# A change to a kernel

A Trainium2 kernel in raw Bass. Each change is traced through the code before it is run; then its result is given, and at the end why.

## The kernel

This version passes the check below. Parts that the changes do not touch are left out, as marked.

~~~python
from contextlib import ExitStack
import concourse.bass as bass
from concourse import mybir
ALU = mybir.AluOpType
ACT = mybir.ActivationFunctionType
AX = mybir.AxisListType
F32 = mybir.dt.float32
F32R = mybir.dt.float32r
BF16 = mybir.dt.bfloat16
I32 = mybir.dt.int32
U32 = mybir.dt.uint32
P = 128
B, L, D = 4, 2048, 512
T = B * L
DC = D // P
N_STATE, TAPS = 16, 4
PROJ = 3 * N_STATE
E, F, TOPK = 64, 256, 8
FC = F // P
GROUPS, TOP_GROUPS = 8, 4
GSIZE = E // GROUPS
ROUTED_SCALE = 2.5
# ... lines 23 to 25 left out
NB = T // P
TILES = T * TOPK // P + E
TABLE = (TILES // P + 1) * P
SUB = 4
WSLOTS = 4
UNROLL, SHORT = 8, 4
# ... lines 32 to 34 left out
def after(eng, sem, count):
    if not isinstance(count, int) or count > 0:
        eng.wait_ge(sem, count)
# ... lines 38 to 42 left out
def constants(nc, k):
    with ExitStack() as ctx:
        ahead_i = ctx.enter_context(nc.sbuf_tensor("ahead_i", [NB, NB], I32))
        ahead = ctx.enter_context(nc.sbuf_tensor("ahead", [NB, NB], F32))
# ... lines 47 to 111 left out
        def _(sp):
            sp.wait_ge(dve_made, 2)
            for b in range(B):
                sp.dma_start(k.wout[N_STATE * b:N_STATE * (b + 1), b, :], k.Wout).then_inc(loaded, 16)
                sp.dma_start(k.wout[B * N_STATE:B * N_STATE + 1, b, :], k.b_out.unsqueeze(0)).then_inc(loaded, 16)
            sp.dma_start(k.router_bias[:], k.b_router.partition_broadcast(P)).then_inc(loaded, 16)
            sp.dma_start(k.rows[T:T + P, :], zeros[:]).then_inc(stored, 16)
            sp.dma_start(k.out[T:T + P, :], zeros[:, 0:D]).then_inc(stored, 16)
            sp.wait_ge(loaded, 16 * (2 * B + 1))
            sp.wait_ge(stored, 32)
def ssm_inputs(nc, k):
    QT = 4
    QL = L // QT
    HB = 64
    with ExitStack() as ctx:
        def sb(name, shape, dt=F32):
            return ctx.enter_context(nc.sbuf_tensor(name, shape, dt))
        def ps(name, shape, dt=F32):
            return ctx.enter_context(nc.psum_tensor(name, shape, dt))
        def sem(name):
            return ctx.enter_context(nc.semaphore("a_" + name))
# ... lines 133 to 148 left out
        turned = [ps(f"a_turned{i}", [P, DC, P]) for i in range(4)]
        product = [ps(f"a_product{i}", [P, QL]) for i in range(2)]
        bias_ps = ps("a_bias_ps", [P, 1])
        w_loaded = sem("w_loaded")
# ... lines 153 to 172 left out
        def _(sp):
            sp.dma_start(win[:], k.Win.rearrange("(c p) n -> p c n", p=P)).then_inc(w_loaded, 16)
            sp.dma_start(taps[:], k.conv_w.rearrange("(c p) o t -> p c (o t)", p=P)).then_inc(w_loaded, 16)
            with nc.allow_non_contiguous_dma(reason="512 biases"):
                sp.dma_start(conv_b[:], k.conv_b.rearrange("(c p) -> p c", p=P)).then_inc(w_loaded, 16)
            for j in range(2):
                sp.dma_start(b_pair[0:N_STATE, j:j + 1], k.b_in[0:N_STATE].unsqueeze(1)).then_inc(w_loaded, 16)
            sp.dma_start(b_pair[N_STATE:PROJ, :], k.b_in[N_STATE:5 * N_STATE].rearrange("(n j) -> n j", j=2)) \
                .then_inc(w_loaded, 16)
# ... lines 182 to 189 left out
        def _(pool):
            def quarter(n):
                pool.wait_ge(var_ready, n + 1)
                nc.gpsimd.tensor_tensor(rstd[:], var_eps[:], k.nhalf[:], ALU.pow).then_inc(rstd_ready, 1)
# ... lines 194 to 196 left out
        def _(v):
            v.sem_inc(normed, SUB)
# ... lines 199 to 203 left out
            v.wait_ge(w_loaded, 16 * 6)
# ... lines 205 to 221 left out
            with v.Fori(0, B * QT) as n:
# ... lines 223 to 231 left out
                for s in range(SUB):
                    v.wait_ge(turned_done, SUB * n + s + 1)
                    nc.vector.tensor_scalar(xn[:, s, :], x_in[:, s, :], moments[:, s, 0:1], rstd[:, s:s + 1],
                                            ALU.subtract, ALU.mult).then_inc(normed, 1)
        @block.tensor
        def _(pe):
            pe.sem_inc(turned_done, SUB)
            pe.sem_inc(product_done, QT)
            pe.wait_ge(w_ready, 1)
            for c in range(DC):
                last = nc.tensor.matmul(bias_ps[0:PROJ, :], win48[:, c, :], conv_b[:, c:c + 1],
                                        start=(c == 0), stop=(c == DC - 1))
            last.then_inc(bias_summed, 1)
            def turn(b, q):
                for s in range(SUB):
# ... lines 247 to 249 left out
                    for c in range(DC):
                        last = nc.tensor.transpose(turned[s][:, c, :], xn[:, s, c * P:(c + 1) * P], k.ident[:])
                    last.then_inc(turned_done, 1)
            def project(b, q):
                pe.wait_ge(xnT_ready, NT * b + min(SUB * (q + 1) + 1, NT) + SUB)
                pe.wait_ge(proj_ready, QT * b + q + 1)
                for pair in range(2):
                    for c in range(DC):
                        at = QL * q + 2 * pair
                        last = nc.tensor.matmul(product[q % 2][:], wtap[:, pair, c, :], xnT[:, c, at:at + QL],
                                                start=(pair == 0 and c == 0), stop=(pair == 1 and c == DC - 1))
                last.then_inc(product_done, 1)
# ... lines 262 to 268 left out
        def _(act):
            act.sem_inc(xnT_ready, SUB)
            act.sem_inc(proj_ready, 2)
# ... lines 272 to 274 left out
            def keep_turned(b, q):
                act.wait_ge(product_done, QT * b + min(q + 2, QT))
                for s in range(SUB):
# ... lines 278 to 280 left out
                    nc.scalar.activation(xnT[:, :, at:at + P], turned[s][:], ACT.Identity).then_inc(xnT_ready, 1)
            def keep_product(b, q):
                act.wait_ge(product_done, QT * b + q + 1 + QT)
                if q == 0:
                    after(act, proj_stored, 32 * b)
                nc.scalar.activation(proj[:, QL * q:QL * (q + 1)], product[q % 2][:], ACT.Identity,
                                     bias=bias[:]).then_inc(proj_ready, 1)
            def batch(b):
# ... lines 289 to 294 left out
                nc.scalar.copy(proj[0:PROJ, L - 1:L], b48[:]).then_inc(last_set, 1)
# ... lines 296 to 299 left out
def scan_states(nc, k):
    R = B * N_STATE
    with ExitStack() as ctx:
        def sb(name, shape, dt=F32):
            return ctx.enter_context(nc.sbuf_tensor("s_" + name, shape, dt))
        def sem(name):
            return ctx.enter_context(nc.semaphore("s_" + name))
# ... lines 307 to 333 left out
        def _(sp):
            for b in range(B):
                sp.dma_start(a_log[N_STATE * b:N_STATE * (b + 1), :], k.A_log.unsqueeze(1)).then_inc(loaded, 16)
# ... lines 337 to 346 left out
        def _(pool):
            nc.gpsimd.memset(k.states[R:R + 1, :], 1.0)
            pool.wait_ge(loaded, 16 * 3 * B)
            nc.gpsimd.tensor_tensor(e_a[:], k.euler[0:R, :], a_log[:], ALU.pow).then_inc(exp_ready, 1)
# ... lines 351 to 368 left out
        def _(v):
# ... lines 370 to 380 left out
            nc.vector.reciprocal(scale_big[:], a_safe[:])
# ... lines 382 to 384 left out
            nc.vector.reciprocal(t4[:], t3[:])
# ... lines 386 to 390 left out
            nc.vector.scalar_tensor_tensor(out=t0[:], in0=delta, scalar=0.0, in1=t4[:], op0=ALU.max,
                                           op1=ALU.subtract).then_inc(softplus_ready, 1)
# ... lines 393 to 402 left out
            nc.vector.reciprocal(t3[:], t3[:])
# ... lines 404 to 417 left out
def token_tiles(nc, k):
    G = L // P
    R = B * N_STATE + 1
    with ExitStack() as ctx:
        def sb(name, shape, dt=F32):
            return ctx.enter_context(nc.sbuf_tensor("t_" + name, shape, dt))
        def ps(name, shape, dt=F32):
            return ctx.enter_context(nc.psum_tensor("t_" + name, shape, dt))
# ... lines 426 to 432 stand in the diff
        x1 = sb("x1", [P, 2, SUB, D])
        stats = sb("stats", [P, SUB, 6])
        moments = sb("moments", [P, SUB, 2])
        var_eps = sb("var_eps", [P, SUB])
        rstd = sb("rstd", [P, SUB])
# ... lines 438 to 447 stand in the diff
        hi4 = sb("hi4", [P, SUB, GROUPS, 4])
        lo4 = sb("lo4", [P, SUB, GROUPS, 4])
# ... lines 450 to 463 left out
        masked = sb("masked", [P, SUB, E])
        top = sb("top", [P, SUB, TOPK])
# ... lines 466 to 471 stand in the diff
        ps_y = ps("ps_y", [P, D])
        ps_x = ps("ps_x", [P, DC, P])
        ps_r = ps("ps_r", [P, SUB, E])
        ps_h = ps("ps_h", [P, FC, P])
        ps_gu = [ps(f"ps_gu{i}", [P, 2, F]) for i in range(2)]
        ps_o = ps("ps_o", [P, D])
        ps_count = ps("ps_count", [E, SUB, P])
        w_loaded = sem("w_loaded")
# ... lines 480 to 484 left out
        rstd_ready = sem("rstd_ready")
        shift_ready = sem("shift_ready")
# ... lines 487 to 500 stand in the diff
        chosen_ready = sem("chosen_ready")
        weights_ready = sem("weights_ready")
        weights_stored = sem("weights_stored")
# ... lines 504 to 508 left out
        rows = k.rows[0:T, :].rearrange("(b j p) d -> b j p d", j=G, p=P)
        out = k.out[0:T, :].rearrange("(b j p) d -> b j p d", j=G, p=P)
        def walk(eng, step):
            def pair(n, first, last):
                for half in range(2):
                    g = 2 * n + half
                    behind = half if first else 2
                    ahead = 1 - half if last else 2
                    for s in range(SUB):
                        step(g, half, s, behind, ahead)
            pair(0, True, False)
            pair(1, False, False)
            with eng.Fori(2, G // 2 - 1) as n:
                pair(n, False, False)
            pair(G // 2 - 1, False, True)
        @block.sync
        def _(sp):
            for j, w in enumerate((k.ws_gate, k.ws_up)):
                sp.dma_start(w_gu[:, j, :, :], w.rearrange("(p c) f -> p c f", c=DC)).then_inc(w_loaded, 16)
            sp.dma_start(w_down[:], k.ws_down.rearrange("(p c) d -> p c d", c=FC)).then_inc(w_loaded, 16)
            sp.dma_start(w_r[:], k.w_router.rearrange("(p c) e -> p c e", c=DC)).then_inc(w_loaded, 16)
# ... lines 530 to 532 left out
            def store_xn(g, half, s):
                sp.wait_ge(normed, SUB * g + s + 1)
                sp.dma_start(rows[s, g, :, 0:D], xn[:, half, s, :]).then_inc(xn_stored[half], 16)
            def store_weights(g):
                sp.wait_ge(weights_ready, g + 1)
                for s in range(SUB):
                    sp.dma_start(rows[s, g, :, D:ROW], weights[:, s, :]).then_inc(weights_stored, 16)
# ... lines 540 to 545 left out
            def store_out(g, s):
                sp.wait_ge(out_made, SUB * g + s + 2)
                sp.dma_start(out[s, g], y_out[:, s, :]).then_inc(out_stored[s], 16)
            def step(g, half, s, behind, ahead):
                if ahead >= 2:
                    load_x(g + 2, s)
# ... lines 552 to 561 stand in the diff
                    store_counts(g - 2, half)
            for g in range(2):
                for s in range(SUB):
                    load_x(g, s)
# ... lines 566 to 572 stand in the diff
            for half, g in enumerate((G - 2, G - 1)):
                store_counts(g, half)
            for half in range(2):
                sp.wait_ge(counts_stored[half], 16 * G // 2)
            load_ranks(SUB * (G - 2), NB)
            for g in (G - 2, G - 1):
                store_weights(g)
            for s in range(SUB):
                sp.wait_ge(out_stored[s], 16 * G)
            for half in range(2):
                sp.wait_ge(xn_stored[half], 16 * SUB * G // 2)
            sp.wait_ge(weights_stored, 16 * SUB * G)
            sp.wait_ge(ranks_loaded, 32)
        @block.gpsimd
        def _(pool):
            def deviation(g):
# ... lines 589 to 599 stand in the diff
            pe.sem_inc(gu_done, 2)
            pe.sem_inc(ht_done, 2)
            pe.sem_inc(o_done, 2)
            def ssm_out(g, half, s):
                if s == 0:
                    pe.wait_ge(chs_ready, g + 1)
                pe.wait_ge(x1_made, SUB * g + s + SUB)
                nc.tensor.matmul(ps_y[:], chs[:, half, :], k.wout[:, s, :], start=True, stop=True).then_inc(y_done, 1)
# ... lines 608 to 625 stand in the diff
                pe.wait_ge(xT_ready, i + 2)
                pe.wait_ge(scored, i + 1)
                for c in range(DC):
                    last = nc.tensor.matmul(ps_r[:, s, :], xT[:, s % 2, c, :],
                                            w_r[:, c, :], start=(c == 0), stop=(c == DC - 1))
# ... lines 631 to 646 stand in the diff
                last.then_inc(ht_done, 1)
            def count(g, half):
                pe.wait_ge(chosen_ready, g + 1)
                after(pe, counts_kept, g)
                for s in range(SUB):
                    if s > 0:
                        previous = chosen[:, half, s - 1, :]
                    elif not isinstance(g, int) or g > 0:
                        previous = chosen[:, 1 - half, SUB - 1, :]
                    else:
                        previous = None
                    last = nc.tensor.matmul(ps_count[:, s, :], chosen[:, half, s, :], k.tri[:], start=True,
                                            stop=previous is None)
                    if previous is not None:
                        last = nc.tensor.matmul(ps_count[:, s, :], previous, k.neg_tri[:], start=False, stop=True)
                last.then_inc(counted, 1)
            def step(g, half, s, behind, ahead):
                if s < 2 and ahead >= 1:
# ... lines 665 to 668 left out
                elif ahead >= 1:
                    after_this = (g + 1, 1 - half, 0)
                else:
# ... lines 672 to 685 stand in the diff
            for s in range(SUB):
# ... lines 687 to 700 stand in the diff
            def normalize(g, half, s):
                if s == 0:
                    act.wait_ge(shift_ready, g + 1)
                    after(act, xn_stored[half], 8 * SUB * (g - half))
                act.wait_ge(xt_done, SUB * g + s + 1)
                nc.scalar.activation(xn[:, half, s, :], x1[:, half, s, :], ACT.Identity, bias=shift[:, s:s + 1],
                                     scale=rstd[:, s:s + 1]).then_inc(normed, 1)
            def keep_x(g, s):
                i = SUB * g + s
# ... lines 710 to 715 stand in the diff
                act.wait_ge(h_made, i + 1)
                nc.scalar.activation(sig[:, s % 2, :], ps_gu[s % 2][:, 0, :], ACT.Sigmoid).then_inc(sig_ready, 1)
            def score(g, half, s):
                i = SUB * g + s
                act.wait_ge(r_done, i + 1)
                if s == 0:
                    after(act, weights_ready, g - 1)
                nc.scalar.activation(scores[:, half, s, :], ps_r[:, s, :], ACT.Sigmoid).then_inc(scored, 1)
            def keep_h(g, s):
# ... lines 725 to 740 stand in the diff
                    copy_states(g + 2, half)
                if s >= 2 and ahead >= 1:
                    for t in (2 * s - 4, 2 * s - 3):
                        normalize(g + 1, 1 - half, t)
                if s < SUB - 1:
# ... lines 746 to 751 stand in the diff
                elif ahead >= 1:
                    score(g + 1, 1 - half, 0)
            for g in range(2):
                copy_states(g, g)
            for s in range(SUB):
# ... lines 757 to 762 stand in the diff
                keep_counts(G - 2 + half, half)
        @block.vector
        def _(v):
# ... lines 766 to 771 stand in the diff
                v.wait_ge(x_loaded[s], 16 * g + 16)
                nc.vector.tensor_tensor(x1[:, half, s, :], x_in[:, s, :], ps_y[:], ALU.add).then_inc(x1_made, 1)
            def spread(g, half, tiles):
# ... lines 775 to 781 left out
                v.drain()
                nc.vector.tensor_scalar(var_eps[:], moments[:, :, 1], LN_EPS, None, ALU.add).then_inc(var_ready, 1)
            def shifts(g):
# ... lines 785 to 790 stand in the diff
                nc.vector.tensor_tensor(silu[:, s % 2, :], sig[:, s % 2, :], ps_gu[s % 2][:, 0, :], ALU.mult)
                v.drain()
                v.wait_ge(ht_done, i + 1)
                nc.vector.tensor_tensor(h[:, s % 2, :], silu[:, s % 2, :], ps_gu[s % 2][:, 1, :],
                                        ALU.mult).then_inc(h_made, 1)
            def finish(g, half, s):
                i = SUB * g + s
                v.wait_ge(o_done, i + 3)
                after(v, out_stored[s], 16 * g)
                nc.vector.tensor_tensor(y_out[:, s, :], x1[:, half, s, :], ps_o[:], ALU.add).then_inc(out_made, 1)
            def group_scores(g, half):
                v.wait_ge(scored, SUB * (g + 1) + SUB)
                nc.vector.tensor_tensor(biased[:], scores[:, half], k.router_bias[:].unsqueeze(1).to_broadcast(
                    [P, SUB, E]), ALU.add)
                v.drain()
                b4 = biased[:].rearrange("p s (g e) -> p (s g) e", e=GSIZE)
                flat = lambda a: a[:].rearrange("p s g e -> p (s g) e")
                nc.vector.tensor_tensor(flat(hi4), b4[:, :, 0:4], b4[:, :, 4:8], ALU.max)
                nc.vector.tensor_tensor(flat(lo4), b4[:, :, 0:4], b4[:, :, 4:8], ALU.min)
                v.drain()
                nc.vector.tensor_tensor(flat(hi2), flat(hi4)[:, :, 0:2], flat(hi4)[:, :, 2:4], ALU.max)
                nc.vector.tensor_tensor(flat(mid2), flat(hi4)[:, :, 0:2], flat(hi4)[:, :, 2:4], ALU.min)
                nc.vector.tensor_tensor(flat(lo2), flat(lo4)[:, :, 0:2], flat(lo4)[:, :, 2:4], ALU.max)
                v.drain()
                nc.vector.tensor_tensor(flat(lo2), flat(lo2), flat(mid2), ALU.max)
                nc.vector.tensor_tensor(hi1[:], hi2[:, :, :, 0], hi2[:, :, :, 1], ALU.max)
                nc.vector.tensor_tensor(mid1[:], hi2[:, :, :, 0], hi2[:, :, :, 1], ALU.min)
                v.drain()
                nc.vector.tensor_tensor(lo1[:], lo2[:, :, :, 0], lo2[:, :, :, 1], ALU.max)
                v.drain()
# ... lines 821 to 827 stand in the diff
                v.drain()
                fourth = gsorted[:, :, TOP_GROUPS - 1:TOP_GROUPS].to_broadcast([P, SUB, GROUPS])
                nc.vector.tensor_tensor(g_above[:], gscore[:], fourth, ALU.is_gt)
# ... lines 831 to 836 stand in the diff
                                                 ALU.mult, ALU.add)
                v.drain()
                nc.vector.scalar_tensor_tensor(out=g_tied[:], in0=g_rank[:], scalar=float(TOP_GROUPS), in1=g_tied[:],
                                               op0=ALU.is_le, op1=ALU.mult)
                v.drain()
                nc.vector.tensor_tensor(g_open[:], g_above[:], g_tied[:], ALU.add)
            def choose(g, half):
                v.drain()
                nc.vector.tensor_tensor(
                    masked[:].rearrange("p s (g e) -> p (s g) e", e=GSIZE),
                    biased[:].rearrange("p s (g e) -> p (s g) e", e=GSIZE),
                    g_open[:].rearrange("p s g -> p (s g)").unsqueeze(2).to_broadcast([P, SUB * GROUPS, GSIZE]),
                    ALU.mult)
                v.drain()
                for s in range(SUB):
                    nc.vector.max(top[:, s, :], masked[:, s, :])
                v.drain()
                for s in range(SUB):
# ... lines 855 to 909 stand in the diff
        def sb(name, shape, dt=F32):
            return ctx.enter_context(nc.sbuf_tensor("q_" + name, shape, dt))
# ... lines 912 to 916 left out
        last = sb("last", [P, 1])
        this = sb("this", [P, Q])
        before = sb("before", [P, Q])
# ... lines 920 to 941 left out
        def ps(name, shape):
            return ctx.enter_context(nc.psum_tensor("q_" + name, shape, F32))
# ... lines 944 to 959 left out
        def _(v):
# ... lines 961 to 972 left out
            nc.vector.tensor_scalar(last[:], upto[:, E - 1:E], -1.0, None, ALU.add)
            nc.vector.tensor_scalar(before[:], k.tile_f[:], -1.0, None, ALU.add)
            v.drain()
            nc.vector.tensor_scalar(this[:], k.tile_f[:], last[:], None, ALU.min)
            nc.vector.tensor_scalar(before[:], before[:], last[:], None, ALU.min)
            nc.vector.tensor_scalar(alive[:], k.tile_f[:], last[:], None, ALU.is_le)
            nc.vector.tensor_scalar(this_row[:], k.tile_row[0:E, :], last[0:E, :], None, ALU.min)
# ... lines 980 to 982 left out
            nc.vector.tensor_tensor(begins[:], ends[:], ps_turned[:, 1, 0:1], ALU.subtract)
# ... lines 984 to 989 left out
            nc.vector.tensor_copy(begins_row[:], begins[:].to_broadcast([E, P])).then_inc(begins_made, 1)
# ... lines 991 to 994 left out
            for q in range(Q):
                for j, (tile, what, of) in enumerate(((this, expert, ones), (this, order, used),
# ... lines 997 to 999 left out
            nc.vector.tensor_tensor(order_of[:], order_of[:], used[:], ALU.subtract)
# ... lines 1001 to 1012 left out
            nc.vector.tensor_tensor(first[:], first[:], k.tile_f[:], ALU.subtract)
# ... lines 1014 to 1027 left out
            for i, (at, to) in enumerate(((0, 512), (512, TABLE))):
# ... lines 1029 to 1031 left out
                nc.vector.tensor_tensor(k.rank[:, at:to], k.rank_row[:, at:to], ps_first[i][:, 0:to - at], ALU.subtract)
        @block.tensor
        def _(pe):
            totals = k.ranks[:, :, P - 1]
            nc.tensor.matmul(ps_total[:], k.left[:], totals, start=True, stop=True).then_inc(totalled, 1)
            nc.tensor.matmul(ps_base[:], totals, k.ahead[:], start=True, stop=True).then_inc(totalled, 1)
# ... lines 1038 to 1043 left out
            for i, (at, to) in enumerate(((0, 512), (512, TABLE))):
# ... lines 1045 to 1049 left out
        def _(sp):
# ... lines 1051 to 1053 left out
            sp.dma_start(k.tiles[:], k.table.rearrange("t f -> (t f)").unsqueeze(0)).then_inc(stored, 16)
            sp.wait_ge(stored, 32)
def expert_tiles(nc, k):
    XS, YS = 8, 8
    AHEAD_FIND, AHEAD_IDS, AHEAD_X = 12, 7, 5
    AHEAD_W, WS = 6, 4
    RETIRE = 3
    with ExitStack() as ctx:
        def sb(name, shape, dt=F32):
            return ctx.enter_context(nc.sbuf_tensor("e_" + name, shape, dt))
        def ps(name, shape, dt=F32):
            return ctx.enter_context(nc.psum_tensor("e_" + name, shape, dt))
        def sem(name):
            return ctx.enter_context(nc.semaphore("e_" + name))
        W = 2 * DC * F + FC * D
        DOWN = 2 * DC * F
# ... lines 1070 to 1076 left out
        xT_high = sb("xT_high", [P, 2, DC, P], F32R)
        xT_low = sb("xT_low", [P, 2, DC, P], F32R)
        silu = sb("silu", [P, 2, F])
        h = sb("h", [P, 2, F])
        hT_high = sb("hT_high", [P, 2, FC, P], F32R)
        hT_low = sb("hT_low", [P, 2, FC, P], F32R)
        y = sb("y", [P, YS, D])
# ... lines 1084 to 1088 left out
        ps_x = ps("ps_x", [P, DC, P])
        ps_gu = [ps(f"ps_gu{i}", [P, 2, F]) for i in range(2)]
        ps_h = ps("ps_h", [P, FC, P])
        ps_find = [ps(f"ps_find{i}", [P, 2, P + 2]) for i in range(2)]
        ps_y = [ps(f"ps_y{i}", [P, D]) for i in range(2)]
        w_loaded = [sem(f"w_loaded{i}") for i in range(WS)]
        marked = sem("marked")
        found = sem("found")
        picked = sem("picked")
# ... lines 1098 to 1107 left out
        w_high_ready = [sem(f"w_high_ready{part}") for part in range(2)]
        w_low_ready = [sem(f"w_low_ready{part}") for part in range(2)]
        xT_high_ready = sem("xT_high_ready")
        xT_low_ready = sem("xT_low_ready")
        weight_ready = sem("weight_ready")
        gu_done = sem("gu_done")
# ... lines 1114 to 1116 left out
        hT_high_ready = sem("hT_high_ready")
        hT_low_ready = sem("hT_low_ready")
# ... lines 1119 to 1129 left out
        def short_walk(eng, step):
            for i in range(UNROLL):
                step(i, i % SHORT, lambda ahead, i=i: (i + ahead) % UNROLL)
            with eng.Fori(UNROLL // SHORT, (TILES - UNROLL) // SHORT) as n:
                even = eng.snap((n & 1) * SHORT, min_val=0, max_val=SHORT)
                odd = eng.snap(SHORT - even, min_val=0, max_val=SHORT)
                for s in range(SHORT):
                    step(SHORT * n + s, s,
                         lambda ahead, s=s: ((even, odd)[(s + ahead) // SHORT % 2] + (s + ahead) % SHORT))
# ... lines 1139 to 1163 left out
        def _(sp):
            words = Words(sp)
            def load_weights(i, s):
# ... lines 1167 to 1170 left out
                sp.wait_ge(w_low_ready[1], entry(sp, i, 2, TILES + 2))
                sp.sem_inc(sp_begun, 1)
                for at, w in ((0, k.we_gate), (DC * F, k.we_up), (DOWN, k.we_down)):
                    sp.dma_start(w_raw[:, bass.ds(half, 1), at:at + DC * F],
                                 w[bass.ds(e, 1)].rearrange("o (p c) f -> p o (c f)", p=P),
                                 cond=words.is_new(s)).then_inc(w_loaded[s % WS], 16)
            def retire(i, s):
                sp.wait_ge(added[s % YS], 16 // YS * (i - s % YS) + 16)
                sp.sem_inc(retired, 1)
# ... lines 1180 to 1184 left out
            sp.sem_inc(retired, 1)
# ... lines 1186 to 1191 left out
        def _(pool):
            def gather(i, s):
# ... lines 1194 to 1196 left out
                pool.sem_inc(pool_begun, 1)
                pool.indirect_dma_start(x[:, s % XS, :], None, k.rows, bass.IndirectOffsetOnAxis(x_ids[:, s:s + 1], 0)) \
                    .then_inc(gathered[s % XS], 16)
            def add(i, s):
# ... lines 1201 to 1203 left out
                pool.sem_inc(pool_begun, 1)
# ... lines 1205 to 1219 left out
        def _(pe):
            words = Words(pe)
            def turn_x(i, s):
# ... lines 1223 to 1225 left out
                for c in range(DC):
                    last = nc.tensor.transpose(ps_x[:, c, :], chunks[:, c, :], k.ident[:])
                last.then_inc(xt_done, 1)
# ... lines 1229 to 1231 left out
            def find(i, experts):
                pe.wait_ge(marked, i + SHORT)
                after(pe, picked, i)
                for t, e in enumerate(experts):
                    last = nc.tensor.matmul(ps_find[t // 2][:, t % 2, :], past[:, t, :],
                                            k.ranks[:, bass.ds(e, 1), :].rearrange("j o t -> j (o t)"), start=True,
                                            stop=True)
                    if t % 2 == 1:
                        last.then_inc(found, 2)
            def gate_up(i, s):
                place = words.place(s)
                high, low = (w[:, bass.ds(place, 1), 0:DOWN].rearrange("p o (j c f) -> p c (o j) f", j=2, c=DC)
                             for w in (w_high, w_low))
                pe.wait_ge(w_low_ready[0], i + 1)
                pe.wait_ge(xT_high_ready, i + 1)
                after(pe, h_made, i - 1)
                n = 0
                for x, w in ((xT_high, high), (xT_high, low), (xT_low, high)):
                    if x is xT_low:
                        pe.wait_ge(xT_low_ready, i + 1)
                    for c in range(DC):
                        last = nc.tensor.matmul(ps_gu[s % 2][:], x[:, s % 2, c, :], w[:, c], start=(n == 0),
                                                stop=(n == 3 * DC - 1))
                        n += 1
                last.then_inc(gu_done, 1)
            def down(i, s):
                place = words.place(s)
                high, low = (w[:, bass.ds(place, 1), DOWN:W].rearrange("p o (c d) -> p c (o d)", c=FC)
                             for w in (w_high, w_low))
                pe.wait_ge(w_low_ready[1], i + 2)
                pe.wait_ge(hT_high_ready, i + 1)
                after(pe, y_made, i - 1)
                n = 0
                for x, w in ((hT_high, high), (hT_high, low), (hT_low, high)):
                    if x is hT_low:
                        pe.wait_ge(hT_low_ready, i + 1)
                    for c in range(FC):
                        last = nc.tensor.matmul(ps_y[s % 2][:], x[:, s % 2, c, :], w[:, c], start=(n == 0),
                                                stop=(n == 3 * FC - 1))
                        n += 1
                last.then_inc(y_done, 1)
            def turn_h(i, s):
                pe.wait_ge(h_made, i + 1)
                after(pe, hT_low_ready, i)
                chunks = h[:, s % 2, :].rearrange("p (q c) -> p c q", c=FC)
                for c in range(FC):
                    last = nc.tensor.transpose(ps_h[:, c, :], chunks[:, c, :], k.ident[:])
                last.then_inc(ht_done, 1)
# ... lines 1280 to 1306 left out
        def _(act):
            words = Words(act)
            def split_high(i, s, part):
                if part == 0:
                    act.wait_ge(w_loaded[s % WS], 48 // WS * (i - s % WS) + 48)
# ... lines 1312 to 1314 left out
                act.sem_inc(act_begun, 1)
                split_weights(act, words, s, lambda half, place: nc.scalar.copy(
                    w_high[:, bass.ds(place, 1), PARTS[part]], w_raw[:, bass.ds(half, 1), PARTS[part]]))
                act.drain().then_inc(w_high_ready[part], 1)
            def keep_x(i, s, slot):
# ... lines 1320 to 1322 left out
                nc.scalar.copy(xT_high[:, s % 2], ps_x[:]).then_inc(xT_high_ready, 1)
# ... lines 1324 to 1329 left out
            def activate(i, s):
                act.wait_ge(gu_done, i + 1)
                after(act, h_made, i - 1)
                nc.scalar.activation(silu[:, s % 2, :], ps_gu[s % 2][:, 0, :], ACT.Silu).then_inc(silu_ready, 1)
            def keep_h(i, s):
                act.wait_ge(ht_done, i + 1)
                after(act, y_done, i - 1)
                nc.scalar.copy(hT_high[:, s % 2], ps_h[:]).then_inc(hT_high_ready, 1)
# ... lines 1338 to 1365 left out
        def _(v):
# ... lines 1367 to 1374 left out
            def keep_low(i, s):
                v.wait_ge(xT_high_ready, i + 1)
                after(v, gu_done, i - 1)
                nc.vector.tensor_tensor(xT_low[:, s % 2], ps_x[:], xT_high[:, s % 2].bitcast(F32),
                                        ALU.subtract).then_inc(xT_low_ready, 1)
            def keep_h_low(i, s):
                v.wait_ge(hT_high_ready, i + 1)
                after(v, y_done, i - 1)
                nc.vector.tensor_tensor(hT_low[:, s % 2], ps_h[:], hT_high[:, s % 2].bitcast(F32),
                                        ALU.subtract).then_inc(hT_low_ready, 1)
# ... lines 1385 to 1442 left out
def program(nc, x, conv_w, conv_b, Win, b_in, Wout, b_out, A_log, w_router, b_router,
            we_gate, we_up, we_down, ws_gate, ws_up, ws_down, out):
    with ExitStack() as ctx:
        def sb(name, shape, dt=F32):
            return ctx.enter_context(nc.sbuf_tensor(name, shape, dt))
# ... lines 1448 to 1476 left out
        with ExitStack() as early:
            def sb(name, shape, dt=F32):
                return early.enter_context(nc.sbuf_tensor(name, shape, dt))
# ... lines 1480 to 1516 left out
~~~

## The check

Each version is built for the chip and then run in the instruction-level simulator with its race detector on. The run must end, and the outputs must be finite and agree with the reference within bounds. A version can fail by a data race, a semaphore race, a deadlock, NaN or inf, wrong values, a read of memory that it has not written, or a refusal by the build. The simulator fills memory that was never written with NaN and refuses most reads of bytes that still belong to an earlier tile.

## Change 1, to the kernel above

~~~diff
--- before.py
+++ after.py
@@ -426,7 +426,11 @@
         def sem(name):
             return ctx.enter_context(nc.semaphore("t_" + name))
         w_gu = sb("w_gu", [P, 2, DC, F])
+        w_gu_high = sb("w_gu_high", [P, 2, DC, F], F32R)
+        w_gu_low = sb("w_gu_low", [P, 2, DC, F], F32R)
         w_down = sb("w_down", [P, FC, D])
+        w_down_high = sb("w_down_high", [P, FC, D], F32R)
+        w_down_low = sb("w_down_low", [P, FC, D], F32R)
         w_r = sb("w_r", [P, DC, E])
         x_in = sb("x_in", [P, SUB, D])
         chs = sb("chs", [R, 2, P])
@@ -438,10 +442,13 @@
         shift = sb("shift", [P, SUB])
         xn = sb("xn", [P, 2, SUB, D])
         xT = sb("xT", [P, 2, DC, P])
+        xT_high = sb("xT_high", [P, 2, DC, P], F32R)
+        xT_low = sb("xT_low", [P, 2, DC, P], F32R)
         sig = sb("sig", [P, 2, F])
         silu = sb("silu", [P, 2, F])
         h = sb("h", [P, 2, F])
-        hT = sb("hT", [P, 2, FC, P])
+        hT_high = sb("hT_high", [P, 2, FC, P], F32R)
+        hT_low = sb("hT_low", [P, 2, FC, P], F32R)
         y_out = sb("y_out", [P, SUB, D])
         scores = sb("scores", [P, 2, SUB, E])
         biased = sb("biased", [P, SUB, E])
@@ -466,6 +473,7 @@
         struck = sb("struck", [P, SUB, E])
         chosen = sb("chosen", [P, 2, SUB, E], BF16)
         picked = sb("picked", [P, SUB, E])
+        partial = sb("partial", [P, SUB, E // 2])
         total = sb("total", [P, SUB])
         weights = sb("weights", [P, SUB, E])
         counts = sb("counts", [E, 2, SUB, P], BF16)
@@ -487,14 +495,19 @@
         normed = sem("normed")
         xn_stored = [sem(f"xn_stored{i}") for i in range(2)]
         xt_done = sem("xt_done")
+        w_high_ready = sem("w_high_ready")
+        w_low_ready = sem("w_low_ready")
         xT_ready = sem("xT_ready")
+        xT_high_ready = sem("xT_high_ready")
+        xT_low_ready = sem("xT_low_ready")
         r_done = sem("r_done")
         scored = sem("scored")
         gu_done = sem("gu_done")
         sig_ready = sem("sig_ready")
         h_made = sem("h_made")
         ht_done = sem("ht_done")
-        hT_ready = sem("hT_ready")
+        hT_high_ready = sem("hT_high_ready")
+        hT_low_ready = sem("hT_low_ready")
         o_done = sem("o_done")
         out_made = sem("out_made")
         out_stored = [sem(f"out_stored{i}") for i in range(SUB)]
@@ -552,10 +565,10 @@
                 if ahead >= 1 and s >= 2:
                     for t in (2 * s - 4, 2 * s - 3):
                         store_xn(g + 1, 1 - half, t)
-                if s > 0:
-                    store_out(g, s - 1)
+                if s >= 2:
+                    store_out(g, s - 2)
                 elif behind >= 1:
-                    store_out(g - 1, SUB - 1)
+                    store_out(g - 1, s + 2)
                 if s == 0 and behind >= 2:
                     store_weights(g - 2)
                 if s == 2 and behind >= 2:
@@ -566,7 +579,8 @@
             for s in range(SUB):
                 store_xn(0, 0, s)
             walk(sp, step)
-            store_out(G - 1, SUB - 1)
+            for s in (SUB - 2, SUB - 1):
+                store_out(G - 1, s)
             for half in range(2):
                 sp.wait_ge(counts_stored[half], 16 * (G // 2 - 1))
             load_ranks(0, SUB * (G - 2))
@@ -589,11 +603,31 @@
                 pool.wait_ge(var_ready, g + 1)
                 after(pool, normed, SUB * g)
                 nc.gpsimd.tensor_tensor(rstd[:], var_eps[:], k.nhalf[:], ALU.pow).then_inc(rstd_ready, 1)
+            def weigh(g, half):
+                pool.wait_ge(chosen_ready, g + 1)
+                nc.gpsimd.tensor_tensor(picked[:], scores[:, half], chosen[:, half], ALU.mult)
+                pool.drain()
+                nc.gpsimd.tensor_tensor(partial[:], picked[:, :, 0:E // 2], picked[:, :, E // 2:E], ALU.add)
+                pool.drain()
+                width = E // 4
+                while width >= 1:
+                    nc.gpsimd.tensor_tensor(partial[:, :, 0:width], partial[:, :, 0:width],
+                                            partial[:, :, width:2 * width], ALU.add)
+                    pool.drain()
+                    width //= 2
+                nc.gpsimd.tensor_scalar(total[:], partial[:, :, 0], 1e-20, 1.0 / ROUTED_SCALE, ALU.add, ALU.mult)
+                pool.drain()
+                after(pool, weights_stored, 16 * SUB * g)
+                nc.gpsimd.tensor_tensor(weights[:], picked[:], total[:].unsqueeze(2).to_broadcast([P, SUB, E]),
+                                        ALU.divide).then_inc(weights_ready, 1)
             def step(g, half, s, behind, ahead):
                 if s == 1 and ahead >= 1:
                     deviation(g + 1)
+                if s == SUB - 1 and behind >= 1:
+                    weigh(g - 1, 1 - half)
             deviation(0)
             walk(pool, step)
+            weigh(G - 1, 1)
         @block.tensor
         def _(pe):
             pe.sem_inc(xt_done, 2 * SUB)
@@ -608,18 +642,23 @@
             def turn_x(g, half, s):
                 i = SUB * g + s
                 pe.wait_ge(normed, i + 1)
-                pe.wait_ge(xT_ready, i + 1)
+                pe.wait_ge(xT_low_ready, i + 1)
                 chunks = xn[:, half, s, :].rearrange("p (q c) -> p c q", c=DC)
                 for c in range(DC):
                     last = nc.tensor.transpose(ps_x[:, c, :], chunks[:, c, :], k.ident[:])
                 last.then_inc(xt_done, 1)
-            def gate_up(g, s):
+            def gate_up(g, s, turned):
                 i = SUB * g + s
-                pe.wait_ge(xT_ready, i + 2)
+                pe.wait_ge(xT_high_ready, i + 2)
                 pe.wait_ge(h_made, i + 1)
-                for c in range(DC):
-                    last = nc.tensor.matmul(ps_gu[s % 2][:], xT[:, s % 2, c, :], w_gu[:, :, c, :],
-                                            start=(c == 0), stop=(c == DC - 1))
+                for j, (x, w) in enumerate(((xT_high, w_gu_high), (xT_high, w_gu_low), (xT_low, w_gu_high))):
+                    if x is xT_low:
+                        if turned:
+                            turn_h(*turned)
+                        pe.wait_ge(xT_low_ready, i + 2)
+                    for c in range(DC):
+                        last = nc.tensor.matmul(ps_gu[s % 2][:], x[:, s % 2, c, :], w[:, :, c, :],
+                                                start=(j == 0 and c == 0), stop=(j == 2 and c == DC - 1))
                 last.then_inc(gu_done, 1)
             def route(g, s):
                 i = SUB * g + s
@@ -631,16 +670,19 @@
                 last.then_inc(r_done, 1)
             def down(g, s):
                 i = SUB * g + s
-                pe.wait_ge(hT_ready, i + 2)
+                pe.wait_ge(hT_high_ready, i + 2)
                 pe.wait_ge(out_made, i + 1)
-                for c in range(FC):
-                    last = nc.tensor.matmul(ps_o[:], hT[:, s % 2, c, :], w_down[:, c, :],
-                                            start=(c == 0), stop=(c == FC - 1))
+                for j, (x, w) in enumerate(((hT_high, w_down_high), (hT_high, w_down_low), (hT_low, w_down_high))):
+                    if x is hT_low:
+                        pe.wait_ge(hT_low_ready, i + 2)
+                    for c in range(FC):
+                        last = nc.tensor.matmul(ps_o[:], x[:, s % 2, c, :], w[:, c, :],
+                                                start=(j == 0 and c == 0), stop=(j == 2 and c == FC - 1))
                 last.then_inc(o_done, 1)
             def turn_h(g, s):
                 i = SUB * g + s
                 pe.wait_ge(h_made, i + 3)
-                pe.wait_ge(hT_ready, i + 1)
+                pe.wait_ge(hT_low_ready, i + 1)
                 chunks = h[:, s % 2, :].rearrange("p (q c) -> p c q", c=FC)
                 for c in range(FC):
                     last = nc.tensor.transpose(ps_h[:, c, :], chunks[:, c, :], k.ident[:])
@@ -672,14 +714,17 @@
                     after_this = None
                 if after_this:
                     turn_x(*after_this)
-                gate_up(g, s)
+                if s > 0:
+                    previous = (g, s - 1)
+                elif behind >= 1:
+                    previous = (g - 1, SUB - 1)
+                else:
+                    previous = None
+                gate_up(g, s, previous)
                 if after_this:
                     route(after_this[0], after_this[2])
-                if s > 0:
-                    down(g, s - 1)
-                elif behind >= 1:
-                    down(g - 1, SUB - 1)
-                turn_h(g, s)
+                if previous:
+                    down(*previous)
                 if s == SUB - 1 and behind >= 1:
                     count(g - 1, 1 - half)
             pe.wait_ge(w_loaded, 16 * 4)
@@ -687,14 +732,17 @@
                 ssm_out(0, 0, s)
             turn_x(0, 0, 0)
             route(0, 0)
+            pe.wait_ge(w_low_ready, 2)
             walk(pe, step)
+            turn_h(G - 1, SUB - 1)
             down(G - 1, SUB - 1)
             count(G - 1, 1)
         @block.scalar
         def _(act):
             act.sem_inc(xT_ready, 1)
+            act.sem_inc(xT_high_ready, 1)
             act.sem_inc(scored, SUB)
-            act.sem_inc(hT_ready, 1)
+            act.sem_inc(hT_high_ready, 1)
             def copy_states(g, half):
                 after(act, y_done, SUB * (g - 1))
                 nc.scalar.copy(chs[:, half, :], k.states[:, bass.ds(P * g, P)]).then_inc(chs_ready, 1)
@@ -710,6 +758,7 @@
                 act.wait_ge(xt_done, i + 1 + 2 * SUB)
                 act.wait_ge(gu_done, i + 1)
                 nc.scalar.copy(xT[:, s % 2], ps_x[:]).then_inc(xT_ready, 1)
+                nc.scalar.copy(xT_high[:, s % 2], ps_x[:]).then_inc(xT_high_ready, 1)
             def sigmoid(g, s):
                 i = SUB * g + s
                 act.wait_ge(gu_done, i + 3)
@@ -725,16 +774,12 @@
                 i = SUB * g + s
                 act.wait_ge(ht_done, i + 3)
                 act.wait_ge(o_done, i + 1)
-                nc.scalar.copy(hT[:, s % 2], ps_h[:]).then_inc(hT_ready, 1)
+                nc.scalar.copy(hT_high[:, s % 2], ps_h[:]).then_inc(hT_high_ready, 1)
             def keep_counts(g, half):
                 act.wait_ge(counted, g + 1)
                 after(act, counts_stored[half], 8 * (g - half))
                 nc.scalar.copy(counts[:, half], ps_count[:]).then_inc(counts_kept, 1)
             def step(g, half, s, behind, ahead):
-                if s > 0:
-                    keep_h(g, s - 1)
-                elif behind >= 1:
-                    keep_h(g - 1, SUB - 1)
                 if s == 1 and behind >= 2:
                     keep_counts(g - 2, half)
                 if s == 1 and ahead >= 2:
@@ -746,6 +791,10 @@
                     keep_x(g, s + 1)
                 elif ahead >= 1:
                     keep_x(g + 1, 0)
+                if s > 0:
+                    keep_h(g, s - 1)
+                elif behind >= 1:
+                    keep_h(g - 1, SUB - 1)
                 sigmoid(g, s)
                 if s < SUB - 1:
                     score(g, half, s + 1)
@@ -757,6 +806,9 @@
                 normalize(0, 0, s)
             keep_x(0, 0)
             score(0, 0, 0)
+            act.wait_ge(w_loaded, 16 * 4)
+            nc.scalar.copy(w_gu_high[:], w_gu[:]).then_inc(w_high_ready, 1)
+            nc.scalar.copy(w_down_high[:], w_down[:]).then_inc(w_high_ready, 1)
             walk(act, step)
             keep_h(G - 1, SUB - 1)
             for half in range(2):
@@ -766,6 +818,8 @@
             v.sem_inc(x1_made, SUB)
             v.sem_inc(h_made, 2)
             v.sem_inc(out_made, 1)
+            v.sem_inc(xT_low_ready, 1)
+            v.sem_inc(hT_low_ready, 1)
             nc.vector.memset(ones8[:], 1.0)
             def residual(g, half, s):
                 v.wait_ge(y_done, SUB * g + s + 1)
@@ -785,6 +839,18 @@
                 v.wait_ge(rstd_ready, g + 1)
                 nc.vector.scalar_tensor_tensor(out=shift[:], in0=moments[:, :, 0], scalar=-1.0, in1=rstd[:],
                                                op0=ALU.mult, op1=ALU.mult).then_inc(shift_ready, 1)
+            def keep_low(g, s):
+                i = SUB * g + s
+                v.wait_ge(xT_high_ready, i + 2)
+                v.wait_ge(gu_done, i + 1)
+                nc.vector.tensor_tensor(xT_low[:, s % 2], ps_x[:], xT_high[:, s % 2].bitcast(F32),
+                                        ALU.subtract).then_inc(xT_low_ready, 1)
+            def keep_h_low(g, s):
+                i = SUB * g + s
+                v.wait_ge(hT_high_ready, i + 2)
+                v.wait_ge(o_done, i + 1)
+                nc.vector.tensor_tensor(hT_low[:, s % 2], ps_h[:], hT_high[:, s % 2].bitcast(F32),
+                                        ALU.subtract).then_inc(hT_low_ready, 1)
             def hidden(g, s):
                 i = SUB * g + s
                 v.wait_ge(sig_ready, i + 1)
@@ -821,7 +887,7 @@
                 nc.vector.tensor_tensor(lo1[:], lo1[:], mid1[:], ALU.max)
                 v.drain()
                 nc.vector.tensor_tensor(gscore[:], hi1[:], lo1[:], ALU.add)
-            def open_groups():
+            def compare_groups():
                 v.drain()
                 for s in range(SUB):
                     nc.vector.max(gsorted[:, s, :], gscore[:, s, :])
@@ -831,6 +897,7 @@
                 nc.vector.tensor_tensor(g_tied[:], gscore[:], fourth, ALU.is_equal)
                 v.drain()
                 nc.vector.tensor_reduce(n_above[:], g_above[:], AX.X, ALU.add)
+            def open_groups():
                 v.drain()
                 for s in range(SUB):
                     nc.vector.tensor_tensor_scan(g_rank[:, s, :], ones8[:], g_tied[:, s, :], n_above[:, s:s + 1],
@@ -855,55 +922,58 @@
                     nc.vector.match_replace(struck[:, s, :], top[:, s, :], masked[:, s, :], NEG)
                 v.drain()
                 after(v, counted, g)
+                after(v, weights_ready, g - 1)
                 nc.vector.tensor_tensor(chosen[:, half], struck[:], masked[:], ALU.not_equal).then_inc(chosen_ready, 1)
-            def weigh(g, half):
-                v.drain()
-                nc.vector.tensor_tensor(picked[:], scores[:, half], chosen[:, half], ALU.mult)
-                v.drain()
-                nc.vector.tensor_reduce(total[:], picked[:], AX.X, ALU.add)
-                v.drain()
-                nc.vector.tensor_scalar(total[:], total[:], 1e-20, None, ALU.add)
-                v.drain()
-                nc.vector.reciprocal(total[:], total[:])
-                v.drain()
-                after(v, weights_stored, 16 * SUB * g)
-                nc.vector.scalar_tensor_tensor(out=weights[:], in0=picked[:], scalar=ROUTED_SCALE,
-                                               in1=total[:].unsqueeze(2).to_broadcast([P, SUB, E]),
-                                               op0=ALU.mult, op1=ALU.mult).then_inc(weights_ready, 1)
             def step(g, half, s, behind, ahead):
                 if s < 2 and ahead >= 1:
-                    for t in (2 * s, 2 * s + 1):
-                        residual(g + 1, 1 - half, t)
+                    residual(g + 1, 1 - half, 2 * s)
+                if s >= 2:
+                    finish(g, half, s - 2)
+                elif behind >= 1:
+                    finish(g - 1, 1 - half, s + 2)
+                if s == 1 and behind >= 1:
+                    v.drain()
+                if s < 2 and ahead >= 1:
+                    residual(g + 1, 1 - half, 2 * s + 1)
                     spread(g + 1, 1 - half, (2 * s, 2 * s + 1))
                 if s == 1 and ahead >= 1:
                     variance()
                 if s == 2 and ahead >= 1:
                     shifts(g + 1)
+                if s == 0 and behind >= 1:
+                    open_groups()
+                if s < SUB - 1:
+                    keep_low(g, s + 1)
+                elif ahead >= 1:
+                    keep_low(g + 1, 0)
+                if s > 0:
+                    keep_h_low(g, s - 1)
+                elif behind >= 1:
+                    keep_h_low(g - 1, SUB - 1)
                 hidden(g, s)
-                if behind >= 1:
-                    if s == 0:
-                        group_scores(g - 1, 1 - half)
-                    elif s == 1:
-                        open_groups()
-                    elif s == 2:
-                        choose(g - 1, 1 - half)
-                    else:
-                        weigh(g - 1, 1 - half)
-                if s > 0:
-                    finish(g, half, s - 1)
-                elif behind >= 1:
-                    finish(g - 1, 1 - half, SUB - 1)
+                if s == 2 and behind >= 1:
+                    choose(g - 1, 1 - half)
+                if s == 3:
+                    group_scores(g, half)
+                    compare_groups()
             for s in range(SUB):
                 residual(0, 0, s)
             spread(0, 0, range(SUB))
             variance()
             shifts(0)
+            keep_low(0, 0)
+            v.wait_ge(w_high_ready, 1)
+            nc.vector.tensor_tensor(w_gu_low[:], w_gu[:], w_gu_high[:].bitcast(F32), ALU.subtract) \
+                .then_inc(w_low_ready, 1)
+            v.wait_ge(w_high_ready, 2)
+            nc.vector.tensor_tensor(w_down_low[:], w_down[:], w_down_high[:].bitcast(F32), ALU.subtract) \
+                .then_inc(w_low_ready, 1)
             walk(v, step)
+            open_groups()
+            finish(G - 1, 1, SUB - 2)
+            choose(G - 1, 1)
+            keep_h_low(G - 1, SUB - 1)
             finish(G - 1, 1, SUB - 1)
-            group_scores(G - 1, 1)
-            open_groups()
-            choose(G - 1, 1)
-            weigh(G - 1, 1)
 def tile_table(nc, k):
     Q = TILES // P + 1
     with ExitStack() as ctx:
~~~

### Trace

1. Hunks, in order.
 - New SBUF: `w_gu_high/low` (8 KiB per partition each), `w_down_high/low` (4 KiB each), `xT_high/low` (4 KiB each), `hT_high/low` (2 KiB each, replacing `hT`), `partial` (512 B).
 - Semaphores: `w_high_ready`, `w_low_ready`, `xT_high_ready`, `xT_low_ready`, `hT_high_ready`, `hT_low_ready`; `hT_ready` goes.
 - SP: `store_out` trails by two tiles, with two in the tail.
 - Pool: gains `weigh`.
 - PE: three-term products; `turn_h` of the previous tile moves inside `gate_up`.
 - ACT: writes the high parts; `keep_h` moves after `keep_x`.
 - Vector: `keep_low`, `keep_h_low`, weight lows, `finish` two tiles late, grouping split into `group_scores`/`compare_groups`, `open_groups`, `choose`.

2. Space. Growth is 16+8+8+2+0.5 = 34.5 KiB. The printed token tensors were about 90 KiB (x1 16, xn 16, w_gu 8, x_in 8, y_out 8, and smaller ones). Some `k` tensors are declared in left-out lines, so no full total can be formed; nothing printed points near 208 KiB. No PSUM tensor is added.

3. Operand legality. `w[:, :, c, :]` is [P,2,256], 512 columns into one bank of `ps_gu`, with both operands F32R. The expert phase already multiplies F32R pairs and subtracts `xT_high.bitcast(F32)` into F32R. The weight subtraction has free dims 2, 4, 256, three at most. Pool operands are all SBUF, so the ban on GpSimd touching PSUM is respected. `ALU.divide` on Pool is new; the Trainium skill does not say whether it is refused.

4. x chain; let i = 4g+s. Can `turn_x(i+1)` overwrite `ps_x` under a reader? It waits `xT_low_ready >= i+2`. The initial 1 plus `keep_low(0..i)` gives i+2. `keep_low(i)` waits `xT_high_ready >= i+2`, raised by the second ACT copy. The first copy is also covered by `route(i)`, which waits `xT_ready >= i+2` earlier on PE. For i=0: `turn_x(0)` needs 1, given by `v.sem_inc(xT_low_ready, 1)`. No two engines overlap on that bank, since the Vector read follows both ACT reads.

5. x slots. `keep_x(i)` and `keep_low(i)` wait `gu_done >= i+1`, meaning 2 + gates 0..i-2, so the slot's last gate is complete. `xT` itself is now read only by `route(i-2)`, which PE issues before `gate_up(i-2)`; matmuls complete in program order. `gate_up(i-2)` also waited on `keep_low(i-2)`, so that reader of `xT_high` is past.

6. `gate_up(i)` with `turn_h(i-1)` inside: a cycle? `turn_h(i-1)` waits `h_made >= i+2`, hidden(0..i-1), and `hT_low_ready >= i`, keep_h_low(0..i-2). Both are in Vector steps up to i-1. Vector's step i asks `keep_low(i+1)`, which needs `turn_x(i+1)` (already issued) and gate i-1. It then asks `keep_h_low(i-1)`, which needs ACT `keep_h(i-1)`, which needs `ht_done >= i+2`, the inner transpose. ACT's `keep_h` now stands before `sigmoid(i)` and after `keep_x(i+1)`, neither of which it blocks. Then gate i ends, since `xT_low_ready >= i+2` came from step i-1. `sigmoid(i)` and `hidden(i)` follow. No cycle. The transpose writes `ps_h`, and the open group is in `ps_gu`. The bank sizes do allow `ps_r` and `ps_h` (1 KiB each) to be packed together; would that collide? The old `turn_h(i)` already ran unordered beside `score(i+1)` reading `ps_r`, so packing would have collided in the passing kernel. The eight tensors are in separate banks.

7. `hT` and `ps_o`. `keep_h(i-1)` and `keep_h_low(i-1)` wait `o_done >= i`, downs 0..i-3, the same slot. `down(i-1)` waits `hT_high_ready >= i+1`, `out_made >= i` (finish 0..i-2) and `hT_low_ready >= i+1`. `finish(i-2)` stands near the start of Vector step i and needs `down(i-2)` from PE step i-1. `hidden(i)` waits `ht_done >= i+1`, turns 0..i-2, so `h` is free.

8. Does the late `finish` lose x1? At step (g,1), `residual(g+1,1-half,3)` overwrites the slot read by `finish(g-1,1-half,3)`. That finish is placed before it, closed by `if s == 1 and behind >= 1: v.drain()`. `residual(..,2)` comes before that drain, but its reader `finish(g-1,..,2)` ran at (g,0), with the drains of `hidden` between. `residual(..,0)` and `(..,1)` follow finishes of (g-1,2) and (g-1,3).

9. The residual at 2s+1 waits `y_done` from an `ssm_out` that needs the first residual; the `finish` between needs only `down(i-2)`, earlier on PE. The calling lines of `ssm_out` are partly left out. SP: `store_out(i-2)` waits `out_made >= i`; for s=0,1 it names `(g-1, s+2)`, matching `finish`. `behind` is 0 at g=0, so nothing negative is asked. The tail stores tiles 2 and 3.

10. Group selection. `group_scores(g)` at (g,3) waits `scored >= 4g+8`: initial 4 plus scores 0..4g+3, the last in ACT step (g,2). `biased`, `g_above`, `g_tied`, `n_above` then live until `open_groups` at (g+1,0) and `choose` at (g+1,2); the next group's overwrite is at (g+1,3). `open_groups` begins with a drain before reading `n_above`, and `choose` drains before `g_open`. For the last group, `open_groups()` and `choose(G-1, 1)` stand after the walk.

11. `weigh` on Pool. `picked` is halved to 32, then widths 16, 8, 4, 2, 1 reduce it to `partial[:, :, 0]`, with a drain after each. All 64 experts are summed. picked/((sum+1e-20)/2.5) equals the former value apart from rounding. Each core stays on its own partitions, so the cross-core hazard does not arise.

12. Waits removed with Vector's `weigh`. `chosen` is reused by `choose(g)`: `counted >= g` covers PE and the new `weights_ready >= g-1` covers Pool through g-2. `scores` is reused by `score(g)` after `weights_ready >= g-1`. `weights` waits `weights_stored >= 64g`, all four stores of each earlier group. Can `weigh(g)` rewrite `picked` while `weigh(g-1)` still reads it? `choose(g)` follows `sig_ready` of step (g+1,0), whose ACT instruction follows `score(g+1,0)`, which waited `weights_ready >= g`. Ordered.

13. Pool deadlock: ACT at (g,3) waits for `weigh(g-1)`, which needs `choose(g-1)` at Vector (g,2) and stores of g-2 at SP (g,0). Pool's `deviation(g+1)` precedes it and needs `normed` through group g. All earlier. `count(g-1)` at PE (g,3) likewise needs `choose(g-1)`.

14. Prologue. ACT waits `w_loaded` 64, makes both highs; Vector makes both lows; PE waits `w_low_ready` 2 before the walk. `keep_low(0,0)` needs only `keep_x(0,0)`, earlier. Every new buffer is written in full before being read.

15. Tail. PE `turn_h` needs `keep_h_low` of tile 62 (in the walk). ACT `keep_h` is next, Vector `choose(G-1)` needs `counted >= 15` from PE (15,3), then `keep_h_low`, `down`, `finish`. Tile 2's `finish` comes before, satisfying `out_made` for the last `down`. It drains.

16. Precision: the router still uses fp32 `xT` and `w_r`, so choices do not move; the shared expert drops only the low×low term.

17. Weighing: no fault was found. The riskiest new access is the x1 overwrite at (g,1), closed by the added `v.drain()`. The remaining doubt is Pool's `divide` and unseen sizes. The forecast is a pass.

Verdict before the run: it passes the check (chance of passing: 83 in 100).

### Result

The version was refused by the build.

~~~text
AssertionError: tensor_tensor on nc.gpsimd: divide with in0 dt.float32, in1 dt.float32 and out dt.float32 has no Pool-engine datapath: with a floating-point out the Pool engine runs only pow, or add, subtract and mult on floating-point inputs (neuron-cc: NCC_IBIR766 "the Pool engine only supports pow/add/subtract/mult for float TensorTensor", or NCC_IXCG966 / NCC_IXCG083 when in0 is a 32- or 64-bit integer); use nc.vector.tensor_tensor
  line 532, in walk: pair(0, True, False)
  line 531, in pair: step(g, half, s, behind, ahead)
  line 627, in step: weigh(g - 1, 1 - half)
  line 621, in weigh: nc.gpsimd.tensor_tensor(weights[:], picked[:], total[:].unsqueeze(2).to_broadcast([P, SUB, E]),
~~~

## Trying a fix

Message: a `tensor_tensor` on `nc.gpsimd` with a floating-point out runs only pow, add, subtract and mult. Its frames lead from `pair(0, True, False)` (line 532) through `step` (531) and `weigh(g - 1, 1 - half)` (627) to the `weights[:]` instruction (621), whose `ALU.divide` the change wrote on moving `weigh` from Vector. No other printed Pool instruction divides. The repair must supply 1/`total` in permitted operations: `deviation` already raises [P, SUB] values to `k.nhalf`, likely -0.5, so that power squared is the reciprocal. Staying on Pool needs no semaphore. Besides, the last `weigh` lacks the order that trace step 12 finds: no `score(G, 0)` waits for `weigh(G - 2)`, so its `picked` write can follow an unfinished read. A drain supplies it.

~~~diff
--- before.py
+++ after.py
@@ -618,7 +618,11 @@
                 nc.gpsimd.tensor_scalar(total[:], partial[:, :, 0], 1e-20, 1.0 / ROUTED_SCALE, ALU.add, ALU.mult)
                 pool.drain()
+                nc.gpsimd.tensor_tensor(total[:], total[:], k.nhalf[:], ALU.pow)
+                pool.drain()
+                nc.gpsimd.tensor_tensor(total[:], total[:], total[:], ALU.mult)
+                pool.drain()
                 after(pool, weights_stored, 16 * SUB * g)
                 nc.gpsimd.tensor_tensor(weights[:], picked[:], total[:].unsqueeze(2).to_broadcast([P, SUB, E]),
-                                        ALU.divide).then_inc(weights_ready, 1)
+                                        ALU.mult).then_inc(weights_ready, 1)
             def step(g, half, s, behind, ahead):
                 if s == 1 and ahead >= 1:
@@ -628,4 +632,5 @@
             deviation(0)
             walk(pool, step)
+            pool.drain()
             weigh(G - 1, 1)
         @block.tensor
~~~

Pow and mult are both on the message's list, and the drains order each read of `total` behind its write. The sum of sigmoid scores is positive, so the power is finite; two more roundings should stay within bounds. No count or tensor changes. The remaining risk is a fault behind this refusal, since the build stopped at the first `weigh`, before the Tensor, Scalar and Vector blocks were built. A pass is likelier than not. Chance of passing: 80 in 100.

The patched version passed the check.

The pass confirms that the divide was the fault that stopped the build, and the patch cures it: a pow and two multiplications replace the divide, and `weigh` stays on Pool. The patched version was not run on a chip. The exponent -0.5 was inferred, since the line that fills `k.nhalf` is left out; the agreeing outputs support it. Three drains are added. The one before the last `weigh` was not tested alone.

## Why change 1 failed

The build's rule for Pool decides the case: a `tensor_tensor` with a floating-point output is limited to pow, or to add, subtract and mult on floating-point inputs. Before the change the rule did not apply to these lines, because `weigh` stood on Vector and took its reciprocal with `nc.vector.reciprocal(total[:], total[:])`. With a reciprocal formed by pow and mult, Pool computes the intended weights up to rounding.

On a chip. The build refuses this version, so no program exists and nothing reaches a chip.

On a chip. The build refuses this version, so no program exists and nothing reaches a chip.

The trace in hindsight. Step 3 went wrong. It named the exact operation, "`ALU.divide` on Pool is new", then left its legality open and let the remaining steps carry a pass. The printed code gave a warning. The passing Pool code computes `rstd` with `ALU.pow` and `k.nhalf`, while every reciprocal in the printed lines stood on Vector, the removed `nc.vector.reciprocal(total[:], total[:])` among them.

Step 12 is also false for the last group. Its chain from `weigh(g-1)` to `weigh(g)` passes through `score(g+1,0)`, which does not exist for g = 15. There `score(15,0)` waits only `weights_ready >= 14`, and `choose(G-1, 1)` likewise asks for 14, neither of which covers `weigh(14)`. In the failing version `weigh(15)` rewrites `picked` with neither a wait on `weigh(14)` nor a drain after its last read. The patched version puts a drain there. Whether the race detector would report its absence was not run.

Step 17's "no fault was found" falls with step 3. Step 9's "needs only" is also too strong: `finish` waits `out_stored[s]` as well, for a store that SP issues four steps earlier.

To carry over. When elementwise work moves from Vector to Pool, check each ALU operation with its dtypes against what Pool accepts: a `tensor_tensor` there with a floating-point output takes only pow, or add, subtract and mult on floating-point inputs. Check the ordering of reused scratch for the last group separately, because steps inside the loop that supplied the order may be absent after it.
